# A change to a kernel

A Trainium2 kernel in raw Bass. Each change is traced through the code before it is run; then its result is given, and at the end why.

## The inputs

From the reference program:

~~~python
kernel_name = 'mk_flamingo_gated_d4_seqx_r8_3ce2c0'
~~~

The reference program's inputs, by name, type and shape:

~~~text
x: float32 [16, 128, 256]
fside_S2_0: float32 [128]
ctx_2048: float32 [16, 128, 256]
mask_BxS2_ik0: int32 [16, 128]
mask_BxSxS2_ff0: float32 [16, 128, 128]
g_xattn: float32 [4]
g_ffn: float32 [4]
L0_xattn_k: float32 [16, 256]
L0_ffn_gate_w: float32 [256, 32]
L0_ffn_w_gate: float32 [32, 256, 96]
L0_ffn_w_up: float32 [32, 256, 96]
L0_ffn_w_down: float32 [32, 96, 256]
L1_xattn_Wq: float32 [256, 256]
L1_xattn_bq: float32 [256]
L1_xattn_Wk: float32 [256, 256]
L1_xattn_bk: float32 [256]
L1_xattn_Wv: float32 [256, 256]
L1_xattn_bv: float32 [256]
L1_xattn_Wo: float32 [256, 256]
L1_xattn_bo: float32 [256]
L1_xattn_ln_gamma: float32 [256]
L1_xattn_ln_beta: float32 [256]
L1_xattn_residual_scale: float32 []
L1_ffn_W_gate: float32 [16, 256]
L1_ffn_W_qkv: float32 [768, 256]
L2_xattn_wq: float32 [256, 2048]
L2_xattn_wk: float32 [256, 512]
L2_xattn_wv: float32 [256, 512]
L2_xattn_wo: float32 [2048, 256]
L2_xattn_wk_ctx: float32 [256, 512]
L2_xattn_wv_ctx: float32 [256, 512]
L2_xattn_q_norm_w: float32 [128]
L2_xattn_k_norm_w: float32 [128]
L2_ffn_gate_w: float32 [1024, 256]
L2_ffn_gate_b: float32 [1024]
L2_ffn_val_w: float32 [1024, 256]
L2_ffn_val_b: float32 [1024]
L2_ffn_out_w: float32 [256, 1024]
L2_ffn_out_b: float32 [256]
L3_xattn_wq: float32 [256, 256]
L3_xattn_bq: float32 [256]
L3_xattn_wk: float32 [256, 256]
L3_xattn_bk: float32 [256]
L3_xattn_wv: float32 [256, 256]
L3_xattn_bv: float32 [256]
L3_xattn_wo: float32 [256, 256]
L3_xattn_bo: float32 [256]
L3_ffn_w12: float32 [8, 256, 256]
L3_ffn_w3: float32 [8, 256, 128]
L3_ffn_router_w: float32 [8, 256]
L3_ffn_expert_bias: float32 [8]
L3_ffn_sw1: float32 [1024, 256]
L3_ffn_sw2: float32 [1024, 256]
L3_ffn_sw3: float32 [256, 1024]
~~~

## The kernel

This version passes the check below. Parts that the changes do not touch are left out, as marked.

~~~python
from contextlib import ExitStack
import concourse.bass as bass
import numpy as np
from concourse import mybir
ALU = mybir.AluOpType
ACT = mybir.ActivationFunctionType
AX = mybir.AxisListType
F32 = mybir.dt.float32
BF16 = mybir.dt.bfloat16
I32 = mybir.dt.int32
U16 = mybir.dt.uint16
B, P, C = 16, 128, 256
# ... lines 13 to 519 left out
def phase_gating0(nc, D, G):
    NE, TOPK, SB = L0["NE"], L0["TOPK"], L0["SB"]
    CAP = 2 * (B * P * TOPK // NE)
    FLOOR = -3.0e38
    with Phase(nc, "gate0") as ph:
# ... lines 525 to 539 left out
        def turned(b):
            if b < SB:
                return xT[b % 4][:]
            return G["xnT"][:, :, (b - SB) * P:(b - SB + 1) * P]
# ... lines 544 to 553 left out
        def _(pe):
            def turn(b):
                pe.wait_ge(nm.xn_ready, b + 1)
                if b >= 2:
                    pe.wait_ge(xT_ready, b - 1)
                for k in range(KC):
                    last = pe.transpose(pT[b % 2][:, k * P:(k + 1) * P], nm.xn[b][:, k * P:(k + 1) * P], G["ident"][:])
                last.then_inc(xT_ps, 1)
            def scores(b):
                pe.wait_ge(xT_ready, b + 1)
                if b >= 2:
                    pe.wait_ge(steps, 2 * (b - 1))
                for k in range(KC):
                    last = pe.matmul(logit(b), lhsT=turned(b)[:, k, :], rhs=G["l0_gate_w"][:, k, :],
                                     start=(k == 0), stop=(k == KC - 1))
                last.then_inc(logits, 1)
            pe.wait_ge(*G["loaded"]["gate"])
            turn(0)
            for b in range(1, B):
                turn(b)
                scores(b - 1)
            scores(B - 1)
            pe.wait_ge(const_in, 48)
            pe.wait_ge(masks, 1)
            picked = chosen[:].rearrange("p b e -> p (b e)")
            pe.matmul(pR[:], lhsT=lower[:], rhs=picked, start=True, stop=True)
            for d in range(1, B):
                pe.matmul(pR[:, d * NE:], lhsT=onesb[:], rhs=picked[:, 0:(B - d) * NE], start=False, stop=True,
                          skip_group_check=True)
            for b in range(SB):
                last = pe.matmul(pC[:, 0:NE], lhsT=onesb[:], rhs=chosen[:, b, :], start=(b == 0), stop=(b == SB - 1))
            last.then_inc(ranks, 1)
        @block.scalar
        def _(act):
            for b in range(B):
                act.wait_ge(xT_ps, b + 1)
                if 4 <= b < SB:
                    act.wait_ge(logits, b - 3)
                act.activation(turned(b), pT[b % 2][:, 0:C].rearrange("p (k t) -> p k t", k=KC),
                               ACT.Copy).then_inc(xT_ready, 1)
            act.wait_ge(steps, 2 * B + 2)
            act.activation(probs[:], probs[:], ACT.Exp).then_inc(exp_done, 1)
        @block.vector
        def _(dve):
            ch = Chain(dve, steps, 2 * B + 13)
            ch.turn(0)
            def best(b):
                dve.wait_ge(logits, b + 1)
                ch(dve.max(top[:, b, :], logit(b)))
                ch(dve.match_replace(replaced[:, b, :], top[:, b, :], logit(b), FLOOR))
            nm.statistics(dve, 0)
            nm.statistics(dve, 1)
            for b in range(B):
                if b % nm.GROUP == 1 and b // nm.GROUP + 2 < B // nm.GROUP:
                    nm.statistics(dve, b // nm.GROUP + 2)
                if b >= SB + len(nm.ring):
                    dve.wait_ge(xT_ps, b - len(nm.ring) + 1)
                nm.normalise(dve, b)
                if b >= 3:
                    best(b - 3)
            for b in range(B - 3, B):
                best(b)
            dve.tensor_scalar(chosen[:], replaced[:], FLOOR, None, ALU.is_equal).then_inc(masks, 1)
            for t in range(2):
                L = pL[t][:, 0:B // 2 * NE].rearrange("p (b e) -> p b e", e=NE)
                ch(dve.tensor_tensor(probs[:, t::2, :], L, top[:, t::2, 0:1].to_broadcast([P, B // 2, NE]),
                                     ALU.subtract))
            dve.wait_ge(masks, 1)
            dve.wait_ge(ranks, 1)
            ch(dve.tensor_scalar(need[:], pC[:, 0:NE], 1.0 / P, 63.5 / P, ALU.mult, ALU.add))
            ch(dve.tensor_scalar(need[:], need[:], ROUND, -ROUND, ALU.add, ALU.add))
            ch(dve.tensor_tensor(prod[:], need[:].unsqueeze(1).to_broadcast([P, NE, NE]),
                                 below[:].rearrange("p (e f) -> p e f", e=NE), ALU.mult))
            ch(dve.tensor_reduce(offs[:], prod[:], AX.X, ALU.add))
            R = pR[:].rearrange("p (b e) -> p b e", e=NE)
            ch(dve.scalar_tensor_tensor(slot[:], R[:, 0:SB, :], 1.0, offs[:].unsqueeze(1).to_broadcast([P, SB, NE]),
                                        ALU.add, ALU.add))
            ch(dve.tensor_tensor(slot[:], slot[:], chosen[:, 0:SB, :], ALU.mult))
            ch(dve.scalar_tensor_tensor(until[:], need[:], float(P), offs[:], ALU.mult, ALU.add))
            dve.wait_ge(exp_done, 1)
            ch(dve.tensor_tensor(probs[:], probs[:], chosen[:], ALU.mult))
            ch(dve.tensor_reduce(red[:], probs[:], AX.X, ALU.add))
# ... lines 636 to 642 stand in the diff
    CH, NC, KT, EC = 384, 8, 3, 4
    XR, YR, GR = 6, 3, 2
    early, late = range(SB, SB + L0["EARLY"]), range(SB + L0["EARLY"], B)
    items = ([("dense", b, c) for b in early for c in range(NC)] + [("routed", j, 0) for j in range(NT)]
             + [("dense", b, c) for b in late for c in range(NC)])
    Q, R0 = len(items), len(early) * NC
    R1 = R0 + NT
    turns = []
    for q in range(Q + 1):
        if R0 <= q + 2 < R1:
            turns.append(("routed", q + 2 - R0))
        if 0 < q:
            turns.append(("hidden", q - 1))
    at = {t: i for i, t in enumerate(turns)}
    outs = {}
    for kind, i, c in items:
        outs.setdefault((kind, i), len(outs))
    lastq = {(kind, i): q for q, (kind, i, c) in enumerate(items)}
    dense_q = [q for q, item in enumerate(items) if item[0] == "dense"]
    lane_at = {dense_q[3 * n + 2]: n for n in range(B)}
    combine_at = {R1 + 4 + 5 * b // 2: b for b in range(SB)}
    assert len(combine_at) == SB and max(combine_at) <= Q + 4
    weight_at = {2 + 2 * b: b for b in range(SB)}
    W = G["W"]
    with Phase(nc, "moe") as ph:
        pG, pU, pT, pO = ([ph.ps(f"{n}{i}") for i in range(2)] for n in ("pG", "pU", "pT", "pO"))
        act_g, hid, hidw = ([ph.sb(f"{n}{i}", [P, CH]) for i in range(2)] for n in ("act_g", "hid", "hidw"))
        hT = [ph.sb(f"hT{i}", [P, KT, P]) for i in range(2)]
        xg = [ph.sb(f"xg{i}", [P, C]) for i in range(XR)]
        xgT = [ph.sb(f"xgT{i}", [P, KC, P]) for i in range(2)]
        y = [ph.sb(f"y{i}", [P, C]) for i in range(YR)]
        yk_all = ph.sb("yk", [P, GR, TOPK * C])
        yk = [yk_all[:, i, :].rearrange("p (k c) -> p k c", k=TOPK) for i in range(GR)]
        slots, slot_i = ph.sb("slots", [P, SB, TOPK]), ph.sb("slot_i", [P, SB, TOPK], I32)
        weight, match = ph.sb("weight", [P, SB, TOPK]), ph.sb("match", [P, TOPK, NE])
        starts = ph.sb("starts", [1, NT])
        passed = yk_all[0:1, :, :].rearrange("p g c -> p (g c)")[:, 0:NT * NE].rearrange("p (j e) -> p j e", e=NE)
        owner, owner_i = ph.sb("owner", [1, NT]), ph.sb("owner_i", [1, NT], I32)
        dx, dy, slot, w_all, xnT = G["route_x"], G["route_y"], G["slot"], G["w_all"], G["xnT"]
        (const_in, steps, slotted, owners, turned, turn_read, gu_ps, silu_done, gated, ready, down_done, out_read,
         scattered, combined) = (
            ph.sem(n) for n in ("const_in", "steps", "slotted", "owners", "turned", "turn_read", "gu_ps", "silu_done",
                                "gated", "ready", "down_done", "out_read", "scattered", "combined"))
        xg_in, y_out = [ph.sem(f"xg_in{i}") for i in range(XR)], [ph.sem(f"y_out{i}") for i in range(YR)]
        yk_in = [ph.sem(f"yk_in{i}") for i in range(GR)]
        lanes = LaneSums(ph, D, G)
        block = ph.block()
        @block.sync
        def _(sp):
            def load(j):
                sp.dma_start(xg[j % XR][:], dx[j * P:(j + 1) * P, :]).then_inc(xg_in[j % XR], 16)
            sp.dma_start(starts[:], D["c_starts0"].unsqueeze(0)).then_inc(const_in, 16)
            lanes_early = len(early) * NC // 3
            lanes.load(sp, 0)
            lanes.load(sp, 1)
            for n in range(2, lanes_early + 1):
                lanes.load(sp, n)
            sp.wait_ge(scattered, 16 * TOPK * SB)
            for j in range(XR):
                load(j)
            for j in range(4):
                sp.wait_ge(turned, at["routed", j] + 1)
                load(j + XR)
            for j in range(NT):
                if j + 4 + XR < NT:
                    sp.wait_ge(turned, at["routed", j + 4] + 1)
                    load(j + 4 + XR)
                sp.wait_ge(out_read, outs["routed", j] + 1)
                sp.dma_start(dy[j * P:(j + 1) * P, :], y[j % YR][:]).then_inc(y_out[j % YR], 16)
            for n in range(lanes_early + 1, lanes_early + 3):
                lanes.load(sp, n)
            sp.wait_ge(down_done, R1)
            sp.wait_ge(combined, 1)
            G["load"](sp, "small")
            for n in range(lanes_early + 3, B):
                lanes.load(sp, n)
        @block.gpsimd
        def _(pool):
            pool.wait_ge(*G["zeroed"])
# ... lines 722 to 728 stand in the diff
                pool.wait_ge(y_out[r], 16 * len(range(r, NT, YR)))
            for b in range(SB):
                if b >= GR:
                    pool.wait_ge(combined, b - GR + 1)
                for k in range(TOPK):
                    pool.indirect_dma_start(yk[b % GR][:, k, :], None, dy,
                                            bass.IndirectOffsetOnAxis(slot_i[:, b, k:k + 1], 0)
                                            ).then_inc(yk_in[b % GR], 16)
        @block.tensor
        def _(pe):
            pe.wait_ge(*G["loaded"]["moe"])
            expert = {}
            def place(t):
                if t >= 2:
                    pe.wait_ge(turn_read, t - 1)
                return pT[t % 2]
            def turn_routed(j):
                bank = place(at["routed", j])
                pe.wait_ge(xg_in[j % XR], 16 * (j // XR + 1))
                for k in range(KC):
                    last = pe.transpose(bank[:, k * P:(k + 1) * P], xg[j % XR][:, k * P:(k + 1) * P], G["ident"][:])
                last.then_inc(turned, 1)
            def turn_hidden(q):
                bank = place(at["hidden", q])
                pe.wait_ge(ready, q + 1)
                if items[q][0] == "routed":
                    last = pe.transpose(bank[0:HID, 0:P], hidw[q % 2][:, 0:HID], G["ident"][:])
                else:
                    for k in range(KT):
                        last = pe.transpose(bank[:, k * P:(k + 1) * P], hidw[q % 2][:, k * P:(k + 1) * P],
                                            G["ident"][:])
                last.then_inc(turned, 1)
            def up(q):
                kind, i, c = items[q]
                if q >= 2:
                    pe.wait_ge(ready, q - 1)
                if kind == "dense":
                    for j, ps in enumerate((pG, pU)):
                        for k in range(KC):
                            w = W["e_gu"][:, k, :].rearrange("p (e t i) -> p e t i", t=2, i=HID)
                            last = pe.matmul(ps[q % 2][:, 0:CH].rearrange("p (e i) -> p e i", i=HID),
                                             lhsT=xnT[:, k, (i - SB) * P:(i - SB + 1) * P],
                                             rhs=w[:, c * EC:(c + 1) * EC, j, :], start=(k == 0), stop=(k == KC - 1))
                else:
                    if i == 0:
                        pe.wait_ge(owners, 1)
                        expert[0] = pe.value_load(owner_i[0:1, 0:1], min_val=0, max_val=NE - 1)
                    pe.wait_ge(turn_read, at["routed", i] + 1)
                    for k in range(KC):
                        last = pe.matmul(pG[q % 2][:, 0:2 * HID], lhsT=xgT[i % 2][:, k, :],
                                         rhs=W["e_gu"][:, k, bass.ds(expert[i] * 2 * HID, 2 * HID)], start=(k == 0),
                                         stop=(k == KC - 1))
                last.then_inc(gu_ps, 1)
                if kind == "routed" and i + 1 < NT:
                    expert[i + 1] = pe.value_load(owner_i[0:1, i + 1:i + 2], min_val=0, max_val=NE - 1)
            def down(q):
                kind, i, c = items[q]
                o = outs[kind, i]
                pe.wait_ge(turn_read, at["hidden", q] + 1)
                if c == 0 and o >= 2:
                    pe.wait_ge(out_read, o - 1)
                if kind == "dense":
                    for k in range(KT):
                        last = pe.matmul(pO[o % 2][:, 0:C], lhsT=hT[q % 2][:, k, :], rhs=W["e_down"][:, c * KT + k, :],
                                         start=(c == 0 and k == 0), stop=(c == NC - 1 and k == KT - 1))
                else:
                    w = W["e_downx"].rearrange("p k c -> p (k c)")[:, bass.ds(expert[i] * C, C)]
                    last = pe.matmul(pO[o % 2][:, 0:C], lhsT=hT[q % 2][0:HID, 0, :], rhs=w, start=True, stop=True)
                last.then_inc(down_done, 1)
            for q in range(Q + 2):
                if q < Q:
                    up(q)
                if R0 <= q + 2 < R1:
                    turn_routed(q + 2 - R0)
                if 0 < q <= Q:
                    turn_hidden(q - 1)
                if q >= 2:
                    down(q - 2)
        @block.scalar
        def _(act):
            def evict_routed(j):
                t = at["routed", j]
                act.wait_ge(turned, t + 1)
                if j >= 2:
                    act.wait_ge(gu_ps, R0 + j - 1)
                act.activation(xgT[j % 2][:].rearrange("p k t -> p (k t)"), pT[t % 2][:, 0:C],
                               ACT.Copy).then_inc(turn_read, 1)
            def evict_hidden(q):
# ... lines 817 to 820 left out
                if items[q][0] == "routed":
                    act.activation(hT[q % 2][0:HID, 0, :], pT[t % 2][0:HID, 0:P], ACT.Copy).then_inc(turn_read, 1)
# ... lines 823 to 825 left out
            def silu(q):
                n = HID if items[q][0] == "routed" else CH
                act.wait_ge(gu_ps, q + 1)
# ... lines 829 to 839 left out
        def _(dve):
            ch = Chain(dve, steps, 256)
            ch.turn(0)
            def weigh(b):
                at_slot = slot[:, b, :].unsqueeze(1).to_broadcast([P, TOPK, NE])
                ch(dve.tensor_tensor(match[:], at_slot, bc(slots[:, b, :], NE), ALU.is_equal))
                ch(dve.tensor_tensor(match[:], match[:], w_all[:, b, :].unsqueeze(1).to_broadcast([P, TOPK, NE]),
# ... lines 847 to 854 left out
            def multiply(q):
# ... lines 856 to 859 left out
                if kind == "routed":
                    dve.tensor_tensor(hidw[q % 2][:, 0:HID], act_g[q % 2][:, 0:HID], pG[q % 2][:, HID:2 * HID],
                                      ALU.mult).then_inc(ready, 1)
                else:
# ... lines 864 to 866 left out
                    dve.tensor_tensor(hidw[q % 2][:].rearrange("p (e i) -> p e i", i=HID),
                                      hid[q % 2][:].rearrange("p (e i) -> p e i", i=HID),
                                      bc(w_all[:, i, c * EC:(c + 1) * EC], HID), ALU.mult).then_inc(ready, 1)
# ... lines 870 to 882 left out
            def combine(b):
                x = G["x_all"][:, b, :]
                dve.wait_ge(yk_in[b % GR], 16 * TOPK * (b // GR + 1))
                for k in range(TOPK):
# ... lines 887 to 889 left out
            for b in range(SB):
# ... lines 891 to 1588 left out
def phase_l2(nc, D, G):
# ... lines 1590 to 1592 left out
    HID = 1024
    HT = HID // P
    with Phase(nc, "l2x") as ph:
# ... lines 1596 to 1629 left out
        f_gate_b, f_val_b, f_out_b, f_gate, f_val = (take(n) for n in (HID, HID, C, HID, HID))
        f_hqT = take(HID // 2).bitcast(BF16).rearrange("p (k t) -> p k t", k=HT)
        f_qx_y = take(C)
        f_th = ph.sb("f_th", [P, HID])
        f_qx_q, f_qh_q = ph.sb("f_qx_q", [P, C], BF16), ph.sb("f_qh_q", [P, HID], BF16)
# ... lines 1635 to 2226 left out
def phase_l3_ffn(nc, D, G, out):
    NE, TOPK, CH, NC = 8, 2, 256, 4
    NT = (B * P * TOPK + NE * (P - 1)) // P
    EARLY, PACE0 = 10, 10
    FLOOR, XR, YR, GR = -3.0e38, 8, 3, 4
    items = ([("shared", b, c) for b in range(EARLY) for c in range(NC)] + [("routed", j, 0) for j in range(NT)]
             + [("shared", b, c) for b in range(EARLY, B) for c in range(NC)])
    Q, R0 = len(items), EARLY * NC
# ... lines 2235 to 2249 left out
    with Phase(nc, "l3f") as ph:
# ... lines 2251 to 2258 left out
        sel, selb = ph.sb("sel", [P, TOPK, B * NE]), ph.sb("selb", [P, B * NE], BF16)
        red, slot = ph.sb("red", [P, B]), ph.sb("slot", [P, B * NE])
        need, offs, until = (ph.sb(n, [P, NE]) for n in ("need", "offs", "until"))
        prod = ph.sb("prod", [P, TOPK, B * NE])
        slots, slot_i = ph.sb("slots", [P, TOPK, B]), ph.sb("slot_i", [P, TOPK, B], I32)
        weight, total = ph.sb("weight", [P, TOPK, B]), ph.sb("total", [P, B])
# ... lines 2265 to 2270 left out
        yk = [ph.sb(f"yk{i}", [P, TOPK, C]) for i in range(GR)]
        dx, dy = G["route_x"], G["route_y"]
        W = G["W"]
        (const_in, logits, exp_done, steps, chosen, ranked, owners, slotted, turned, turn_read, gu_ps,
         silu_done, hid_done, down_done, out_read, scattered, combined, stored) = (
            ph.sem(n) for n in ("const_in", "logits", "exp_done", "steps", "chosen", "ranked", "owners",
                                "slotted", "turned", "turn_read", "gu_ps", "silu_done", "hid_done", "down_done",
# ... lines 2278 to 2287 left out
        def _(sp):
# ... lines 2289 to 2296 left out
            sp.wait_ge(scattered, 16 * TOPK * B)
# ... lines 2298 to 2310 left out
        def _(pool):
# ... lines 2312 to 2314 left out
            for b in range(B):
                for k in range(TOPK):
                    pool.wait_ge(gu_ps, PACE0 + 2 * (TOPK * b + k) // 3)
# ... lines 2318 to 2321 left out
            for b in range(B):
                if b >= GR:
                    pool.wait_ge(combined, b - GR + 1)
                pool.wait_ge(gu_ps, min(R1 + 1 + 3 * b // 2, Q))
                for k in range(TOPK):
# ... lines 2327 to 2330 left out
        def _(pe):
# ... lines 2332 to 2356 left out
            def up(q):
# ... lines 2358 to 2373 left out
                last.then_inc(gu_ps, 1)
# ... lines 2375 to 2425 left out
        def _(act):
# ... lines 2427 to 2431 left out
            def evict_routed(j):
                t = at["routed", j]
                act.wait_ge(turned, t + 1)
                if j >= 2:
                    act.wait_ge(gu_ps, R0 + j - 1)
# ... lines 2437 to 2445 left out
            def silu(q):
                _, n = sources(q)
                act.wait_ge(gu_ps, q + 1)
# ... lines 2449 to 2467 left out
        def _(dve):
# ... lines 2469 to 2491 left out
            def route_slots():
# ... lines 2493 to 2502 left out
                ch(dve.tensor_tensor(prod[:], sel[:], slot[:].unsqueeze(1).to_broadcast([P, TOPK, n]), ALU.mult))
# ... lines 2504 to 2512 left out
            def route_weights():
                n = B * NE
                ch(dve.tensor_tensor(prod[:], sel[:], score[:].rearrange("p b e -> p (b e)").unsqueeze(1)
                                     .to_broadcast([P, TOPK, n]), ALU.mult))
# ... lines 2517 to 2520 left out
                ch(dve.scalar_tensor_tensor(weight[:], weight[:], G["tg"][:, 7:8],
                                            total[:].unsqueeze(1).to_broadcast([P, TOPK, B]), ALU.mult, ALU.mult))
# ... lines 2523 to 2544 left out
            def combine(b):
# ... lines 2546 to 2548 left out
                dve.wait_ge(yk_in[b % GR], 16 * TOPK * (b // GR + 1))
# ... lines 2550 to 2582 left out
def program(nc, D, out):
    with ExitStack() as top:
# ... lines 2585 to 2604 left out
        W["e_downx"] = small[0:L0["HID"], 64:64 + 32 * C].rearrange("p (k n) -> p k n", k=32)
        rows = P * L0["NT"]
# ... lines 2607 to 2627 left out
        def load(sp, what):
# ... lines 2629 to 2634 left out
            if what == "zero":
                sp.dma_start(G["route_x"].rearrange("(j p) c -> p j c", p=P),
                             D["c_zero"].unsqueeze(1).to_broadcast([P, L0["NT"], C])).then_inc(sems["zero"], 16)
# ... lines 2638 to 2647 left out
        with Phase(nc, "moe_data") as md:
            SB, NE = L0["SB"], L0["NE"]
            G["xn_kept"] = [md.sb(f"xn{b}", [P, C]) for b in range(SB)]
            G["xnT"], G["w_all"] = md.sb("xnT", [P, KC, (B - SB) * P]), md.sb("w_all", [P, B, NE])
            G["slot"] = md.sb("slot", [P, SB, NE])
# ... lines 2653 to 2677 left out
def constants():
# ... lines 2679 to 2683 left out
    return {
# ... lines 2685 to 2701 left out
        "c_starts0": (P * np.arange(L0["NT"])).astype(np.float32),
# ... lines 2703 to 2759 left out
~~~

## The check

Each version is built for the chip and then run in the instruction-level simulator with its race detector on. The run must end, and the outputs must be finite and agree with the reference within bounds. A version can fail by a data race, a semaphore race, a deadlock, NaN or inf, wrong values, a read of memory that it has not written, or a refusal by the build. The simulator fills memory that was never written with NaN and refuses most reads of bytes that still belong to an earlier tile. The race detector takes semaphore waits and drains, with what follows from them, as order. Queue order serves between TensorE's matmuls and transposes, except in the row-tile case below; on another engine it does not order a compute instruction's write after an earlier compute instruction's read, whatever the distance. It also counts as data races, when nothing orders them, two engines on one PSUM bank and 32-partition quadrant, reads included; two matmuls from different row tiles of one tiling mode into one bank and quadrant; and two Pool instructions in which different Q7 cores both read or both write the same 16 partitions, the cores being counted from each operand's start partition. A wait on an engine's compute instruction covers its earlier compute instructions. Most reads of SBUF or PSUM bytes last written under another tensor's name are refused, padding included.

## Change 1, to the kernel above

~~~diff
--- before.py
+++ after.py
@@ -636,7 +636,7 @@
             ch(dve.reciprocal(rec[:], red[:]))
             ch(dve.tensor_tensor(probs[:], probs[:], bc(rec[:], NE), ALU.mult))
             dve.scalar_tensor_tensor(G["w_all"][:], R, float(CAP), probs[:], ALU.is_lt, ALU.mult)
-L0 = {"NE": 32, "TOPK": 8, "SB": 9, "EARLY": 4, "HID": 96}
+L0 = {"NE": 32, "TOPK": 8, "SB": 10, "EARLY": 3, "HID": 96}
 L0["NT"] = (L0["SB"] * P * L0["TOPK"] + L0["NE"] * (P - 1)) // P
 def phase_l0_ffn(nc, D, G):
     NE, TOPK, SB, NT, HID = L0["NE"], L0["TOPK"], L0["SB"], L0["NT"], L0["HID"]
@@ -722,7 +722,7 @@
             pool.wait_ge(slotted, 1)
             for b in range(SB):
                 for k in range(TOPK):
-                    pool.wait_ge(gu_ps, 1 + 5 * (TOPK * b + k) // 12)
+                    pool.wait_ge(gu_ps, 1 + 2 * (TOPK * b + k) // 7)
                     pool.indirect_dma_start(dx, bass.IndirectOffsetOnAxis(slot_i[:, b, k:k + 1], 0), G["xn_kept"][b][:],
                                             None).then_inc(scattered, 16)
             for r in range(YR):
~~~

### Trace

1. Hunk one sets `L0["SB"]` 9 to 10 and `"EARLY"` 4 to 3. It touches NT, `early`, `late`, R0, `xn_kept`, `xnT`, `slot`, `slots`, `starts`, `owner`, `passed`, route rows, lane and combine schedules. Hunk two changes the scatter's wait on `gu_ps` from `1 + 5 * (TOPK * b + k) // 12` to `1 + 2 * (TOPK * b + k) // 7`.

2. Counts. NT was (9216+4064)//128 = 103 and becomes (10240+4064)//128 = 111. `early` is 10..12, so R0 falls from 32 to 24; R1 = 24+111 = 135, as before; `late` is 13..15, so Q = 159, as before. `dense_q` has 48 entries, and `dense_q[3 * n + 2]` peaks at index 47, so it stays in range by exactly one lane's worth.

3. Assertion. `combine_at` has keys 139, 141, 144, 146, 149, 151, 154, 156, 159, 161. They are ten distinct keys and 161 <= Q+4 = 163. `weight_at` ends at 20, before R0.

4. Does the scatter wait for an `up` that itself waits for the scatter? The first wait is 1; the middle one, index 40, is 1+80//7 = 12; the last, index 79, is 1+158//7 = 23. PE first calls `turn_routed(0)` at q = 22, after `up(22)`, whose increment makes `gu_ps` 23. `turn_routed(0)` waits for `xg_in[0]`, whose load follows `sp.wait_ge(scattered, 16 * TOPK * SB)` = 1280 = 80*16. The last scatter can therefore issue while PE stands at the turn. There is no slack, but the cycle stays open.

5. Does sync reach that wait? `lanes_early` = 24//3 = 8, so `lanes.load` runs to n = 8 first. Lanes 0..7 sit at q = 2, 5, ..., 20, 23. The body of `LaneSums` is left out. The two unlooped loads fit two buffers, under which load 8 needs lane 6 at q = 20. With PE held after `up(22)`, `turn_hidden(20)` is already done, so the vector work for 20 can finish. A one-buffer ring would need lane 7 at q = 23, which is unreachable then; nothing printed shows one.

6. Late lanes: lane 8 is at 137, lane 9 at 140, lane 10 at 143. Loads 9 and 10 follow the dy stores. Under two buffers load 10 waits for lane 8 at 137, then sync waits for `down_done` 135 and `combined` 1, from step 139. Load 11 serves lane 11 at 146, after 139. No cycle appears.

7. Routed rings. Loads 0..5, then j+6 for four, then `j + 4 + XR < NT` ends at j = 100 with load 110, all 111 loaded. Each `y_out[r]` gets 37 stores, which is `len(range(r, NT, YR))`; the pool's target is 592 each. The first gathers follow them, and `combined` guards reuse from b = 2 to b = 9.

8. Does `passed` still fit its alias? `yk_all` has 2*8*256 = 4096 elements on partition 0; NT*NE is 3552. It fits.

9. Who writes the tenth kept block? `turned(9)` now uses `xT[1]`; ACT waits for `logits` 6, so scores(5) has finished reading that buffer. Blocks 10..15 go to `xnT`, indices 0..5, and dense items 10..15 use `i - SB` 0..5. `xn_kept[9]` is allocated by `range(SB)`; the line joining it to `nm.xn` is left out. The ring wait `b >= SB + len(nm.ring)` moves with SB.

10. Numbers in routing: `pC` accumulates b = 0..9, `slot` takes `R[:, 0:SB, :]`, and weights still compare the global rank with CAP = 1024. Padding tiles total at most 111, the NT formula's bound. `c_starts0`, the broadcast of `c_zero` and `rows` follow L0.

11. Space: `xn_kept` grows 1024 bytes per partition and `xnT` shrinks 1024. `slot` adds 128, and the six small moe tiles add 32 each. Growth is small.

12. Does `Chain(dve, steps, 256)` hold one more block? In the gate, 2*B+13 equals the chained steps exactly, and that count is independent of SB. In moe the steps per block are partly left out and so is `Chain`, so 256 cannot be tested here.

13. Placement of `owners` on the vector queue is left out; PE needs it at `up(24)`, now earlier by eight items. The printed lines fix no conflict with it.

14. Weighing: the riskiest point is the scatter's last wait of 23 against PE blocked at q = 22; `up(q)` preceding `turn_routed(q + 2 - R0)` closes it. The unseen lane ring depth and chain bound remain, and a deadlock there would be the likeliest failure. The forecast is a pass.

Verdict before the run: it passes the check (chance of passing: 75 in 100).

### Result

The version passed the check. It also gave the right result on a Trainium2 chip.

## Why change 1 passed

A near version deadlocked:

~~~text
DeadlockException: Deadlock detected!
simulate(): machine quiescent with 10 timeline(s) still parked — deadlock:
  Core 0: PE waits for SP, SP waits for PL, PL waits for PE.
  The program has branches, so an instruction said to be still to come may never run.
  Core 0: PE is stuck at I-2935 (Matmult, kernel.py:749): moe_xg_in0 (Sem126) is 0 and must be >= 16. SP I-1582 (DMACopy, kernel.py:693) would add 16, but SP is stuck at it; 18 more instructions would add to it.
[cut]
~~~

From that version to this one:

~~~diff
--- before.py
+++ after.py
@@ -723,5 +723,5 @@
             for b in range(SB):
                 for k in range(TOPK):
-                    pool.wait_ge(gu_ps, 1 + 3 * (TOPK * b + k) // 10)
+                    pool.wait_ge(gu_ps, 1 + 2 * (TOPK * b + k) // 7)
                     pool.indirect_dma_start(dx, bass.IndirectOffsetOnAxis(slot_i[:, b, k:k + 1], 0), G["xn_kept"][b][:],
                                             None).then_inc(scattered, 16)
~~~

The change to `"EARLY": 3` puts R0 at 3*8 = 24, so PE reaches `turn_routed(0)` at q = 22, just after `up(22)` has made `gu_ps` 23. There it waits for `xg_in[0]`. Sync issues that load only after `sp.wait_ge(scattered, 16 * TOPK * SB)`, 1280, that is, all 80 scatters. So no scatter may wait for more than 23. With `1 + 2 * (TOPK * b + k) // 7` the last one, index 79, waits for 1 + 158//7 = 23, and it passes with nothing to spare.

The near version has `1 + 3 * (TOPK * b + k) // 10`. Indices 77 to 79 wait for 24, so `scattered` stops at 77*16 = 1232. The message shows this circle: PE at a Matmult on `moe_xg_in0`, which is 0 and must be 16, SP stuck at the DMACopy that would add 16, and "SP waits for PL, PL waits for PE". The rule comes from the code: a scatter's threshold must not exceed the `gu_ps` that PE reaches before it needs the scattered rows. The semaphores of SP and Pool are cut from the message and are read off the code.

The trace in hindsight. The forecast was right. Step 4 decided it: 23 against 23, with "There is no slack"; the near version's last wait, 24, exceeds that bound by one. Step 2 is false in "in range by exactly one lane's worth": index 47 is the last of 48 entries, so nothing is spare. Step 10 is false in "Padding tiles total at most 111": all tiles total at most 111, padding at most 31. Steps 5, 6, 9, 12 and 13 rested partly on left-out lines (`LaneSums`, the link from `xn_kept` to `nm.xn`, `Chain`, the placing of `owners`). The pass settles those doubts for this version in the simulator, and the chip gave the right result.

To carry over. When a change moves the step at which a consumer first needs scattered rows, recompute the largest paced wait of the scatters and compare it with the count the pacing engine has reached when it blocks on those rows.
